# Conditioned top-2 mixture-of-experts feed-forward layer with clamped gated activation

A Trainium2 kernel in raw Bass, and a series of changes to it. Each change is traced through the code, then its result is given.

The kernel conditions x group by group with a matrix product and a Gelu, computes router logits, and lets VectorE choose two experts per token and a row in the buffer xs for each pair. GpSimd scatters the rows into xs with indirect DMAs; the expert loop then runs over pairs of 128-row blocks, loading them into yg, transposing, multiplying by the owning expert's weights and scattering the results to rs. For precision each weight chunk is split in two: ScalarE copies wgu_raw or wd_raw into the FP32R high part and counts on s_whi, and an in-place subtraction turns the raw buffer into the low part and counts on s_wlo. Every engine has its own program under nc.Block, and only explicit semaphore waits order one engine against another.

## The inputs

The reference program's inputs, by name, type and shape:

~~~text
x: float32 [2, 1024, 256]
fside_Bx1x1024x16_0: float32 [2, 1, 256, 16]
cond_1024: float32 [2, 256]
L0_cond_W: float32 [256, 256]
L0_cond_fc_bias: float32 [256]
L0_ffn_router_weight: float32 [256, 16]
L0_ffn_gate_up_proj: float32 [16, 256, 256]
L0_ffn_gate_up_proj_bias: float32 [16, 256]
L0_ffn_down_proj: float32 [16, 128, 256]
L0_ffn_down_proj_bias: float32 [16, 256]
~~~

## The kernel

This version passes the check below. Parts that the changes do not touch are left out, as marked.

~~~python
import math
import concourse.bass as bass
from concourse import mybir
from contextlib import ExitStack
FP32 = mybir.dt.float32
FP32R = mybir.dt.float32r
BF16 = mybir.dt.bfloat16
U32 = mybir.dt.uint32
I32 = mybir.dt.int32
ALU = mybir.AluOpType
ACT = mybir.ActivationFunctionType
AX = mybir.AxisListType
ALPHA, LIMIT = 1.702, 7.0
GLU_MAX = LIMIT / (1.0 + math.exp(-ALPHA * LIMIT))
def adaln_moe_ffn(nc, x, fside, cond, cond_w, fc_bias, router_w, gate_up, gate_up_bias, down, down_bias, out):
    P = 128
    B, S, H = x.shape
    R = fside.shape[3]
    E, _, F2 = gate_up.shape
    INTER = F2 // 2
    TOPK = 2
    T = B * S
    NT = T // P
    HC = H // P
    GT = 4
    NG = NT // GT
    GPB = NG // B
    NB = T * TOPK // P + E - 1
    EARLY = 8
    SOON = 16
    CLASSES = 5
    V = CLASSES * E
    PARTS_READ = 3
    PAIRS = -(-NB // 2)
    STORES = 4
    YG = 16
    RES = 8
    REGION = T + P
    DUMMY = E * REGION
    XROWS = DUMMY + P
    WCOLS = 1024
    GU_CHUNKS = E * HC * F2 // WCOLS
    CHUNKS = GU_CHUNKS + E * H // WCOLS
    WARM_START, WARM_W, WARM_RANKS, WARM_SIZE, WARM_TABLE, WARM_EXPERTS = 11, 4, 8, 8, 8, 20
    PARTS = ("hi", "lo")
    RW = H + 2
    PAD_ROWS = 4
    SKIP = T * TOPK
    x_v = x.rearrange("b (t p) h -> p (b t) h", p=P)
    out_v = out.rearrange("b (t p) h -> p (b t) h", p=P)
    xs = nc.dram_tensor("dispatched", (XROWS, RW), FP32, kind="Internal").ap()
    rs = nc.dram_tensor("pair_results", (T * TOPK, H), FP32, kind="Internal").ap()
    rs_v = rs.rearrange("(t p k) h -> p t k h", p=P, k=TOPK)
    ctx = ExitStack()
    with ctx:
        def sb(name, shape, dt=FP32):
            return ctx.enter_context(nc.sbuf_tensor(name, shape, dt))
        def sem(name):
            return ctx.enter_context(nc.semaphore(name))
        x_sb = sb("x_sb", [P, NT, H])
        fs_nat = sb("fs_nat", [P, B, HC, R])
        fcb = sb("fcb", [P, HC])
        cnd = sb("cnd", [P, B, HC])
        rw = sb("rw", [P, HC, E])
        wgu_raw = sb("wgu_raw", [P, E * HC * F2])
        wd_raw = sb("wd_raw", [P, E * H])
        wgu = {"hi": sb("wgu_hi", [P, E * HC * F2], FP32R), "lo": wgu_raw[:, :].bitcast(FP32R)}
        wd = {"hi": sb("wd_hi", [P, E * H], FP32R), "lo": wd_raw[:, :].bitcast(FP32R)}
        braw = sb("braw", [E, 2, F2])
        bsplit = {part: sb(f"bsplit_{part}", [E, 2, F2], FP32R) for part in PARTS}
        gub = sb("gub", [P, F2], FP32R)
        bias_of = sb("bias_of", [P, NB], FP32R)
        pick = sb("pick", [V, P])
        dnb = sb("dnb", [P, H], FP32R)
# ... lines 75 to 81 left out
        ebase = sb("ebase", [P, E])
        iota_blk = sb("iota_blk", [V, NB])
        iota_row = sb("iota_row", [V, NB])
        iota_cnt = sb("iota_cnt", [V, 2, NT])
        late = sb("late", [V, CLASSES + 1])
# ... lines 87 to 123 left out
        base = sb("base", [V, 1])
        started = sb("started", [V, NB])
        owner = sb("owner", [V, NB])
        rowown = sb("rowown", [V, NB])
        table = sb("table", [1, 2, NB], I32)
        ends = sb("ends", [1, E], I32)
        early_sum = sb("early_sum", [1, 1])
        wait_early = sb("wait_early", [1, 2], I32)
        filled = sb("filled", [1, PARTS_READ, STORES])
        landed = sb("landed", [1, PARTS_READ, STORES], I32)
        blk_e = sb("blk_e", [P, NB])
        yg = sb("yg", [P, YG, RW])
        second = sb("second", [P, 4])
        idx = sb("idx", [P, NB], U32)
        ygT = {part: sb(f"ygT_{part}", [P, 2, 2, HC, P], FP32R) for part in PARTS}
        glu, up1, act = (room[:, n, :].rearrange("p (b j f) -> p b j f", b=2, j=2) for n in range(3))
        actT = {part: sb(f"actT_{part}", [P, 2, 2, P], FP32R) for part in PARTS}
        res = sb("res", [P, RES, H])
        spare = sb("spare", [P, T], FP32)
        xT = yg[:, :, :].rearrange("p a b -> p (a b)")[:, 0:2 * HC * GT * P].rearrange(
            "p (b c s) -> p b c s", b=2, c=HC)
        yT = res[:, :, :].rearrange("p a b -> p (a b)").rearrange("p (b c s) -> p b c s", b=2, c=HC)
        yrow_room = yrow[:, :, :].rearrange("p t h -> p (t h)")
        back_room = [yrow_room[:, 0:GT * TOPK * H], yrow_room[:, GT * TOPK * H:2 * GT * TOPK * H], spare[:, :],
                     yrow_room[:, 0:GT * TOPK * H]]
        back = [r.rearrange("p (t k h) -> p t k h", t=GT, k=TOPK) for r in back_room]
        bank = [ctx.enter_context(nc.psum_tensor(f"bank{i}", [P, 512], FP32)) for i in range(8)]
        s_ident0 = sem("s_ident0")
        s_ident = sem("s_ident")
        s_const = sem("s_const")
        s_pad = sem("s_pad")
        s_dest = sem("s_dest")
        s_side_in = sem("s_side_in")
        s_w_in = sem("s_w_in")
        s_bias_in = sem("s_bias_in")
        s_router_in = sem("s_router_in")
        s_x = [sem(f"s_x{g}") for g in range(NG)]
        s_w = [sem(f"s_w{n}") for n in range(CHUNKS)]
        s_whi = sem("s_whi")
        s_wlo = sem("s_wlo")
        s_bsplit = sem("s_bsplit")
        s_dnb0 = sem("s_dnb0")
        s_dnb = sem("s_dnb")
        s_ups = sem("s_ups")
        s_gub0 = sem("s_gub0")
        s_gub = sem("s_gub")
        s_wT_ps = sem("s_wT_ps")
        s_wT = sem("s_wT")
        s_side_ps = sem("s_side_ps")
        s_eb = sem("s_eb")
        s_dummy = sem("s_dummy")
        s_fsT_ps = sem("s_fsT_ps")
        s_fsT = sem("s_fsT")
        s_weff = sem("s_weff")
        s_cbias = sem("s_cbias")
        s_xT_ps = sem("s_xT_ps")
        s_xT = sem("s_xT")
        s_xT_act = sem("s_xT_act")
        s_cond = sem("s_cond")
        s_yT = sem("s_yT")
        s_lg_ps = sem("s_lg_ps")
        s_lg = sem("s_lg")
# ... lines 186 to 202 left out
        s_table = sem("s_table")
        s_blk_e = sem("s_blk_e")
        s_landed = sem("s_landed")
        s_yg = [sem(f"s_yg{n}") for n in range(YG // 2)]
# ... lines 207 to 245 left out
        block = ctx.enter_context(nc.Block())
        def need(eng, semaphore, value):
            if value > 0:
                eng.wait_ge(semaphore, value)
        def table_values(engine, row, start, n, top_value):
            return nc.values_load_multi_w_load_instructions(
                row[0:1, start:start + n], engines=[engine], min_val=0, max_val=top_value,
                skip_runtime_bounds_check_because="the table's rows and experts come from counts that sum to "
                                                  "the number of pairs, whatever the inputs")[1]
        halves = [[range(t, t + GT // 2) for t in (g * GT, g * GT + GT // 2)] for g in range(NG)]
        def in_pair(p):
            return min(2, NB - 2 * p)
        SUM_AT = {PAIRS - 5 + n: (n // 2, n % 2) for n in range(NG)}
        STORE_AT = {p + 1: 2 * n for n, p in enumerate(SUM_AT)}
        def chunk(tiles, n):
            gu, dn = tiles
            return gu[:, n * WCOLS:(n + 1) * WCOLS] if n < GU_CHUNKS else \
                dn[:, (n - GU_CHUNKS) * WCOLS:(n - GU_CHUNKS + 1) * WCOLS]
        @block.sync
        def _(sp):
            sp.dma_start(fs_nat[:, :, :, :], fside.rearrange("b a (c p) r -> p (b a) c r", p=P)).then_inc(s_side_in, 16)
            sp.dma_start(w_nat[:, :, :], cond_w.rearrange("(c p) i -> p c i", p=P)).then_inc(s_w_in, 16)
            def load_x(g):
                sp.dma_start(x_sb[:, g * GT:(g + 1) * GT, :], x_v[:, g * GT:(g + 1) * GT, :]).then_inc(s_x[g], 16)
            def load_weights(n):
                if n < GU_CHUNKS:
                    e, ne = n * WCOLS // (HC * F2), WCOLS // (HC * F2)
                    sp.dma_start(chunk((wgu_raw, wd_raw), n).rearrange("p (e c f) -> p (e c) f", c=HC, f=F2),
                                 gate_up[e:e + ne, :, :].rearrange("e (c p) f -> p (e c) f", p=P)).then_inc(s_w[n], 16)
                else:
                    e, ne = (n - GU_CHUNKS) * WCOLS // H, WCOLS // H
                    sp.dma_start(chunk((wgu_raw, wd_raw), n).rearrange("p (e h) -> p e h", h=H),
                                 down[e:e + ne, :, :].rearrange("e p h -> p e h")).then_inc(s_w[n], 16)
# ... lines 279 to 301 left out
            for n, part in enumerate(PARTS):
                sp.dma_start(gub[n * E:(n + 1) * E, :].bitcast(FP32),
                             bsplit[part][:, 0, :].bitcast(FP32)).then_inc(s_gub, 16)
            sp.wait_ge(s_dnb0, 1)
            for n, part in enumerate(PARTS):
                sp.dma_start(dnb[n * E:(n + 1) * E, :].bitcast(FP32),
                             bsplit[part][:, 1, :].bitcast(FP32)).then_inc(s_dnb, 16)
            sp.wait_ge(s_dummy, 16)
            sp.wait_ge(s_table, 1)
            end_rows = table_values(mybir.EngineType.SP, ends, 0, E, XROWS - P)
            for e in range(E):
                sp.dma_start(xs[bass.ds(end_rows[e], P), :].rearrange("(a b) c -> a b c", b=PAD_ROWS),
                             pad[:, :, :]).then_inc(s_pads, 16)
            def load_blocks(lo, hi):
                rows = table_values(mybir.EngineType.SP, table[0:1, 0, :], lo, hi - lo, XROWS - P)
                for r in range(lo, hi):
                    if r >= YG and r % 4 == 0:
                        sp.wait_ge(s_idx, (r - YG) // 4 + 1)
                    sp.dma_start(yg[:, r % YG, :], xs[bass.ds(rows[r - lo], P), :]).then_inc(s_yg[r % YG // 2], 16)
            rows_landed = sp.value_load(wait_early[0:1, 1:2], min_val=1, max_val=2)
            for g in range(NG - 1):
# ... lines 323 to 328 left out
            def results_stored(n):
                wanted = [sp.value_load(landed[0:1, n, u:u + 1], min_val=16, max_val=32 * -(-PAIRS // STORES))
                          for u in range(STORES)]
                for u in range(STORES):
                    sp.wait_ge(s_stored[u], wanted[u])
            def read_back(g):
                for h in range(2):
                    sp.dma_start(back[g][:, 2 * h:2 * h + 2, :, :],
                                 rs_v[:, g * GT + 2 * h:g * GT + 2 * h + 2, :, :]).then_inc(s_back[g][h], 16)
# ... lines 338 to 349 left out
        def _(pool):
            nc.gpsimd.memset(ident[:, :], 0.0).then_inc(s_ident0, 1)
            pool.wait_ge(s_ident0, 1)
            nc.gpsimd.affine_select(out=ident[:, :], in_=ident[:, :], compare_op=ALU.not_equal, fill=1.0,
                                    base=0, pattern=[[-1, P]], channel_multiplier=1).then_inc(s_ident, 1)
            nc.gpsimd.memset(pad[:, :, 0:H], 0.0).then_inc(s_pad, 1)
            nc.gpsimd.memset(pad[:, :, H:H + 1], float(SKIP)).then_inc(s_pad, 1)
            nc.gpsimd.memset(pad[:, :, H + 1:RW], -1.0).then_inc(s_pad, 1)
            def iota(where, **kw):
                return nc.gpsimd.iota(where, allow_small_or_imprecise_dtypes=True, **kw)
# ... lines 360 to 363 left out
            iota(yrow[:, :, H], pattern=[[TOPK * P, NT]], base=0, channel_multiplier=TOPK).then_inc(s_dest, 1)
            pool.wait_ge(s_const, 1)
            nc.gpsimd.affine_select(out=tri[:, :], in_=tri[:, :], compare_op=ALU.is_gt, fill=0.0,
                                    base=0, pattern=[[1, P]], channel_multiplier=-1).then_inc(s_const, 1)
# ... lines 368 to 375 left out
            nc.gpsimd.memset(parts[:, :, :], 0.0).then_inc(s_const, 1)
            iota(iota_blk[:, :], pattern=[[1, NB]], base=0, channel_multiplier=0).then_inc(s_const, 1)
            iota(iota_row[:, :], pattern=[[P, NB]], base=0, channel_multiplier=0).then_inc(s_const, 1)
            iota(iota_cnt[:, 0, :], pattern=[[P, NT]], base=P - 1, channel_multiplier=0).then_inc(s_const, 1)
            iota(iota_cnt[:, 1, :], pattern=[[P, NT]], base=0, channel_multiplier=0).then_inc(s_const, 1)
            iota(expert, pattern=[[0, 1]], base=0, channel_multiplier=1).then_inc(s_const, 1)
            pool.wait_ge(s_const, 17)
            nc.gpsimd.affine_select(out=before[:, :], in_=before[:, :], compare_op=ALU.is_gt, fill=0.0,
                                    base=0, pattern=[[1, V]], channel_multiplier=-1).then_inc(s_const, 1)
# ... lines 385 to 388 left out
            for c in range(CLASSES):
                if c:
                    pool.wait_ge(s_const, 20 + c)
                nc.gpsimd.affine_select(out=pick[:, 0:2 * E], in_=pick[:, 0:2 * E], compare_op=ALU.not_equal, fill=1.0,
                                        base=-c * E, pattern=[[0, 2], [-1, E]],
                                        channel_multiplier=1).then_inc(s_const, 1)
            nc.gpsimd.tensor_tensor(of_class[:, 0:CLASSES], late[:, 0:CLASSES], late[:, 1:CLASSES + 1],
                                    ALU.subtract).then_inc(s_const, 1)
            nc.gpsimd.tensor_scalar(upto[:, :], late[:, CLASSES + 1 - PARTS_READ:CLASSES + 1], -1.0, 1.0,
                                    ALU.mult, ALU.add).then_inc(s_const, 1)
            nc.gpsimd.tensor_tensor(vtmp, late[:, 1:2], late[:, 2:3], ALU.add).then_inc(s_const, 1)
            nc.gpsimd.tensor_tensor(vtmp2, late[:, 3:4], late[:, 4:5], ALU.add).then_inc(s_const, 1)
            pool.wait_ge(s_const, 29)
            nc.gpsimd.tensor_tensor(parts[:, 0, 0:1], of_class[:, 0:1], of_class[:, 2:3], ALU.subtract).then_inc(s_const, 1)
            nc.gpsimd.tensor_tensor(parts[:, 0, 1:CLASSES], of_class[:, 1:CLASSES], of_class[:, 2:CLASSES + 1],
                                    ALU.subtract).then_inc(s_const, 1)
            nc.gpsimd.tensor_tensor(parts[:, 1, 0:1], of_class[:, 1:2], of_class[:, 2:3], ALU.add).then_inc(s_const, 1)
            nc.gpsimd.tensor_scalar(parts[:, 1, 1:CLASSES], of_class[:, 2:CLASSES + 1], 1.0, None,
                                    ALU.mult).then_inc(s_const, 1)
            nc.gpsimd.tensor_tensor(vtmp, vtmp, vtmp2, ALU.add).then_inc(s_const, 1)
            pool.wait_ge(s_const, 34)
            nc.gpsimd.tensor_scalar(vtmp, vtmp, float(-E), None, ALU.mult).then_inc(s_const, 1)
            pool.wait_ge(s_const, 35)
            nc.gpsimd.tensor_tensor(expert, expert, vtmp, ALU.add).then_inc(s_const, 1)
            pool.wait_ge(s_const, 36)
            nc.gpsimd.tensor_scalar(row0, expert, float(REGION), float(-DUMMY), ALU.mult, ALU.add).then_inc(s_const, 1)
            pool.wait_ge(s_dest, 1)
            for g in range(NG):
                pool.wait_ge(s_slot, g + 1)
                for h in range(2):
                    pool.wait_ge(s_yn, 2 * g + h + 1)
                    for t in halves[g][h]:
                        for k in range(TOPK):
                            nc.gpsimd.indirect_dma_start(
                                out=xs, out_offset=bass.IndirectOffsetOnAxis(ap=slot[:, t, k:k + 1], axis=0),
                                in_=yrow[:, t, :], in_offset=None).then_inc(s_disp[g], 16)
            for g in range(NG):
                pool.wait_ge(s_disp[g], 16 * TOPK * GT)
            pool.wait_ge(s_pads, 16 * E)
            pool.sem_inc(s_rows, 1)
            last_row = pool.to_reg(SKIP - 1)
            for p in range(PAIRS):
                pool.wait_ge(s_idx, p // 2 + 1)
                pool.wait_ge(s_res, p + 1)
                for n in range(2 * p, 2 * p + in_pair(p)):
                    nc.gpsimd.indirect_dma_start(
                        out=rs, out_offset=bass.IndirectOffsetOnAxis(ap=idx[:, n:n + 1], axis=0),
                        in_=res[:, n % RES, :], in_offset=None,
                        bounds_check=last_row, oob_is_err=False).then_inc(s_stored[p % STORES], 16)
        @block.scalar
        def _(act_e):
# ... lines 440 to 448 left out
            def weights_hi(n):
                act_e.wait_ge(s_w[n], 16)
                nc.scalar.activation(chunk((wgu["hi"], wd["hi"]), n), chunk((wgu_raw, wd_raw), n),
                                     ACT.Copy).then_inc(s_whi, 1)
            def gelu(g, oc):
                act_e.wait_ge(s_cond, g * HC + oc + 1)
                if g >= 2 and oc == 0:
                    act_e.wait_ge(s_yn_ps, 2 * (g - 1))
                nc.scalar.activation(yT[:, g % 2, oc, :], cond_ps[oc][:, :], ACT.Gelu,
                                     bias=cbias[:, g // GPB, oc:oc + 1]).then_inc(s_yT, 1)
            def rows_by_token(g):
                for h in range(2):
                    act_e.wait_ge(s_yn_ps, 2 * g + h + 1)
                    t = g * GT + 2 * h
                    nc.scalar.activation(yrow[:, t:t + 2, 0:H], yn_ps[h], ACT.Copy).then_inc(s_yn, 1)
            def copy_xT(g):
                for c in range(HC):
                    act_e.wait_ge(s_xT_ps, g * HC + c + 1)
                    nc.scalar.activation(xT[:, g % 2, c, :], xT_ps[c][:, :], ACT.Copy).then_inc(s_xT_act, 1)
# ... lines 468 to 495 left out
            def load_early(*blocks):
                for r in blocks:
                    act_e.dma_start(yg[:, r, :], xs[bass.ds(rows[r], P), :]).then_inc(s_yg[r // 2], 16)
            def y_hi(p):
                b, n = p % 2, in_pair(p)
                act_e.wait_ge(s_ygT_ps, p + 1)
                need(act_e, s_gu, p - 1)
                nc.scalar.activation(ygT["hi"][:, b, 0:n], ygT_ps[b][:, 0:n], ACT.Copy).then_inc(s_yhi, 1)
            def act_hi(p):
                b, n = p % 2, in_pair(p)
                act_e.wait_ge(s_actT_ps, p + 1)
                need(act_e, s_dn, p - 1)
                nc.scalar.activation(actT["hi"][:, b, 0:n, :], actT_ps[:, 0:n, :], ACT.Copy).then_inc(s_ahi, 1)
            def gelu_sigmoid(p):
                b, n = p % 2, in_pair(p)
                act_e.wait_ge(s_gu, p + 1)
                need(act_e, s_act, p - 1)
                nc.scalar.activation(glu[:, b, 0:n], gu_ps[b][:, 0:n, 0:F2:2],
                                     ACT.Gelu_apprx_sigmoid).then_inc(s_glu, 1)
            def copy_res(p):
                b, n = p % 2, in_pair(p)
                act_e.wait_ge(s_dn, p + 1)
                need(act_e, s_stored[p % STORES], 32 * (p // STORES))
                at = 2 * p % RES
                nc.scalar.activation(res[:, at:at + n, :], dn_ps[b][:, 0:n, :], ACT.Copy).then_inc(s_res, 1)
            def store_sums(t):
                act_e.wait_ge(s_sum, t + 2)
                act_e.dma_start(out_v[:, t:t + 2, :], x_sb[:, t:t + 2, :]).then_inc(s_out, 16)
# ... lines 524 to 546 left out
        def _(pe):
            def warm_up(n, free):
                for _ in range(n):
                    nc.tensor.transpose(free[:, 0:P], ident[:, :], ident[:, :])
# ... lines 551 to 564 left out
            def side_product(b):
                pe.wait_ge(s_fsT, 2)
                for ic in range(HC):
                    last = nc.tensor.matmul(bank[6 + b][:, ic * H:(ic + 1) * H], fsTs[:, b, ic * P:(ic + 1) * P],
                                            fsT[:, b, :], start=True, stop=True)
                last.then_inc(s_side_ps, 1)
            def xT_copied(g, c):
                if g == 0:
                    pe.wait_ge(*((s_xT, 1), (s_xT_act, 1))[c])
                elif g == 1:
                    pe.wait_ge(s_xT, 2 + c)
                else:
                    pe.wait_ge(s_xT_act, 2 + (g - 2) * HC + c)
            def transpose_x(g):
                pe.wait_ge(s_x[g], 16)
                for c in range(HC):
                    if g >= 1:
                        xT_copied(g - 1, c)
                    for q in range(GT):
                        last = nc.tensor.transpose(xT_ps[c][:, q * P:(q + 1) * P],
                                                   x_sb[:, g * GT + q, c * P:(c + 1) * P], ident[:, :])
                    last.then_inc(s_xT_ps, 1)
            def cond_product(g, oc):
                if oc == 0:
                    for c in range(HC):
                        xT_copied(g, c)
                if g >= 1:
                    pe.wait_ge(s_yT, (g - 1) * HC + oc + 1)
                for ic in range(HC):
                    last = nc.tensor.matmul(cond_ps[oc][:, :], weff[:, g // GPB, ic, oc * P:(oc + 1) * P],
                                            xT[:, g % 2, ic, :], start=(ic == 0), stop=(ic == HC - 1))
                last.then_inc(s_cond, 1)
            def logits(g):
                pe.wait_ge(s_yT, (g + 1) * HC)
                if g >= 1:
                    pe.wait_ge(s_lg, g)
                for q in range(GT):
                    for c in range(HC):
                        last = nc.tensor.matmul(lg_ps[:, q, :], yT[:, g % 2, c, q * P:(q + 1) * P], rw[:, c, :],
                                                start=(c == 0), stop=(c == HC - 1))
                last.then_inc(s_lg_ps, 1)
            def y_by_token(g):
                for h in range(2):
                    if g >= 1:
                        pe.wait_ge(s_yn, 2 * (g - 1) + h + 1)
                    for j in range(2):
                        q = 2 * h + j
                        for c in range(HC):
                            last = nc.tensor.transpose(yn_ps[h][:, j, c * P:(c + 1) * P],
                                                       yT[:, g % 2, c, q * P:(q + 1) * P], ident[:, :])
                    last.then_inc(s_yn_ps, 1)
            def expert_counts(column, groups):
                for n, g in enumerate(groups):
                    nc.tensor.matmul(cnt_ps[:, column:column + 1],
                                     gsum[:, g, :, :].rearrange("p c e -> p (c e)"), ones_b[:, 0:1],
                                     start=(n == 0), stop=(n == len(groups) - 1))
# ... lines 621 to 640 left out
            def room_for_soon():
                pe.wait_ge(s_fill, 1)
                nc.tensor.matmul(cap_ps, before_e[:, :], fillable[:, :], start=True, stop=False)
                nc.tensor.matmul(cap_ps, of_class[:, 0:1].broadcast_to([V, V]), early, start=False,
                                 stop=True).then_inc(s_cap, 1)
# ... lines 646 to 682 left out
            TERMS = (("hi", "hi"), ("hi", "lo"), ("lo", "hi"))
            owners = {}
            def transpose_y(p):
                pe.wait_ge(s_yg[p % (YG // 2)], 32 * (p // (YG // 2)) + 16 * in_pair(p))
                for j in range(in_pair(p)):
                    for c in range(HC):
                        last = nc.tensor.transpose(ygT_ps[p % 2][:, j, c, :], yg[:, (2 * p + j) % YG, c * P:(c + 1) * P],
                                                   ident[:, :])
                last.then_inc(s_ygT_ps, 1)
            def gate_up_product(p):
                pe.wait_ge(s_ylo, p + 1)
                for j in range(in_pair(p)):
                    e = owners[2 * p + j]
                    nc.tensor.matmul(gu_ps[p % 2][:, j, :],
                                     bias_of[:, 2 * p + j:2 * p + j + 1].broadcast_to([P, P]), gub[:, :],
                                     start=True, stop=False)
                    for c in range(HC):
                        for n, (yp, wp) in enumerate(TERMS):
                            last = nc.tensor.matmul(gu_ps[p % 2][:, j, :], ygT[yp][:, p % 2, j, c, :],
                                                    wgu[wp][:, bass.ds(e * (HC * F2) + c * F2, F2)],
                                                    start=False, stop=(c == HC - 1 and n == len(TERMS) - 1))
                last.then_inc(s_gu, 1)
            def transpose_act(p):
                pe.wait_ge(s_act, p + 1)
                need(pe, s_alo, p)
                for j in range(in_pair(p)):
                    last = nc.tensor.transpose(actT_ps[:, j, :], act[:, p % 2, j, :], ident[:, :])
                last.then_inc(s_actT_ps, 1)
            def down_product(p):
                pe.wait_ge(s_alo, p + 1)
                need(pe, s_res, p - 1)
                for j in range(in_pair(p)):
                    e = owners[2 * p + j]
                    nc.tensor.matmul(dn_ps[p % 2][:, j, :],
                                     bias_of[:, 2 * p + j:2 * p + j + 1].broadcast_to([P, P]), dnb[:, :],
                                     start=True, stop=False)
                    for n, (ap, wp) in enumerate(TERMS):
                        last = nc.tensor.matmul(dn_ps[p % 2][:, j, :], actT[ap][:, p % 2, j, :],
                                                wd[wp][:, bass.ds(e * H, H)],
                                                start=False, stop=(n == len(TERMS) - 1))
                last.then_inc(s_dn, 1)
            pe.wait_ge(s_table, 1)
            warm_up(WARM_EXPERTS, bank[3])
            transpose_y(0)
            pe.wait_ge(s_gub, 32)
            pe.wait_ge(s_blk_e, 1)
            pe.wait_ge(s_wlo, GU_CHUNKS)
            for p in range(PAIRS):
                if p % 4 == 0:
                    n = min(8, NB - 2 * p)
                    for i, value in enumerate(table_values(mybir.EngineType.PE, table[0:1, 1, :], 2 * p, n, E - 1)):
                        owners[2 * p + i] = value
                if p + 1 < PAIRS:
                    transpose_y(p + 1)
                gate_up_product(p)
                if p >= 1:
                    transpose_act(p - 1)
                if p == 2:
                    pe.wait_ge(s_wlo, CHUNKS)
                    pe.wait_ge(s_dnb, 32)
                if p >= 2:
                    down_product(p - 2)
            down_product(PAIRS - 2)
            transpose_act(PAIRS - 1)
            down_product(PAIRS - 1)
        @block.vector
        def _(dve):
            own_steps = [0]
            def after(ins):
                own_steps[0] += 1
                ins.then_inc(s_v, 1)
                dve.wait_ge(s_v, own_steps[0])
            dve.wait_ge(s_fsT, 1)
            nc.vector.tensor_scalar(fsTs[:, :, :], fsT[:, :, :], 1.0 / (H * R), None, ALU.mult).then_inc(s_fsT, 1)
            def add_side(b):
                dve.wait_ge(s_side_ps, b + 1)
                dve.wait_ge(s_wT, 1)
                nc.vector.tensor_tensor(weff[:, b, :, :], bank[6 + b][:, :].rearrange("p (c h) -> p c h", c=HC),
                                        wT[:, :, :], ALU.add).then_inc(s_weff, 1)
            def split_biases():
                dve.wait_ge(s_eb, 32)
                ups = braw[:, 0, 1:F2:2]
                nc.vector.tensor_scalar(ups, ups, 1.0, None, ALU.add).then_inc(s_ups, 1)
                dve.wait_ge(s_ups, 1)
                nc.vector.tensor_copy(bsplit["hi"][:, :, :], braw[:, :, :]).then_inc(s_bsplit, 1)
                dve.wait_ge(s_bsplit, 1)
                nc.vector.tensor_tensor(bsplit["lo"][:, :, :], braw[:, :, :], bsplit["hi"][:, :, :].bitcast(FP32),
                                        ALU.subtract).then_inc(s_bsplit, 1)
            def weights_lo(*chunks):
                for n in chunks:
                    dve.wait_ge(s_whi, n + 1)
                    nc.vector.tensor_tensor(chunk((wgu["lo"], wd["lo"]), n), chunk((wgu_raw, wd_raw), n),
                                            chunk((wgu["hi"], wd["hi"]), n).bitcast(FP32),
                                            ALU.subtract).then_inc(s_wlo, 1)
            def copy_xT(g):
                for c in range(HC if g else 1):
                    dve.wait_ge(s_xT_ps, g * HC + c + 1)
                    nc.vector.tensor_copy(xT[:, g % 2, c, :], xT_ps[c][:, :]).then_inc(s_xT, 1)
            def choose(g):
                ts = slice(g * GT, (g + 1) * GT)
                dve.wait_ge(s_lg_ps, g + 1)
                nc.vector.tensor_copy(lg[:, ts, :], lg_ps).then_inc(s_lg, 1)
                dve.wait_ge(s_lg, g + 1)
                for t in range(g * GT, (g + 1) * GT):
                    last = nc.vector.max(top[:, t, :], lg[:, t, :])
                after(last)
                for t in range(g * GT, (g + 1) * GT):
                    last = nc.vector.max_index(topi[:, t, :], top[:, t, :], lg[:, t, :])
                after(last)
                if g >= 1:
                    dve.wait_ge(s_rank, g)
                after(nc.vector.tensor_tensor(
                    mask[:, :, :, :], topi[:, ts, 0:TOPK].unsqueeze(3).broadcast_to([P, GT, TOPK, E]),
                    iota_e[:, :].unsqueeze(1).unsqueeze(1).broadcast_to([P, GT, TOPK, E]), ALU.is_equal))
                after(nc.vector.tensor_tensor(multi[:, :, :], mask[:, :, 0, :], mask[:, :, 1, :], ALU.add))
                with nc.allow_low_precision("counts up to 8 are exact"):
                    nc.vector.tensor_reduce(
                        gsum[:, g, :, :],
                        multi[:, :, :].rearrange("p t e -> p e t").unsqueeze(1).broadcast_to([P, CLASSES, E, GT]),
                        axis=AX.X, op=ALU.add).then_inc(s_gsum, 1)
                nc.vector.tensor_copy(yrow[:, ts, H + 1], topi[:, ts, 1])
            def add_region(g):
                dve.wait_ge(s_rank, g + 1)
                after(nc.vector.tensor_tensor(rbase[:, :, :], rank_ps,
                                              ebase[:, :].unsqueeze(1).broadcast_to([P, GT, E]), ALU.add))
            def write_slots(g):
                ts = slice(g * GT, (g + 1) * GT)
                after(nc.vector.tensor_tensor(prod[:, :, :, :], mask[:, :, :, :],
                                              rbase[:, :, :].unsqueeze(2).broadcast_to([P, GT, TOPK, E]), ALU.mult))
                with nc.allow_low_precision("row numbers are integers below 2^24"):
                    nc.vector.tensor_reduce(slot[:, ts, :], prod[:, :, :, :], axis=AX.X, op=ALU.add).then_inc(s_slot, 1)
            def place(g):
                add_region(g)
                write_slots(g)
            add_side(0)
            copy_xT(0)
            dve.wait_ge(s_bias_in, 16 * (1 + B))
            for b in range(B):
                last = nc.vector.tensor_tensor(cbias[:, b, :], cnd[:, b, :], fcb[:, :], ALU.add)
            last.then_inc(s_cbias, 1)
            add_side(1)
            dve.wait_ge(s_const, 37)
            weights_lo(0)
            copy_xT(1)
            weights_lo(1)
            choose(0)
            place(0)
            dve.wait_ge(s_yT, 4)
            weights_lo(2, 3)
            choose(1)
            place(1)
            def blocks_of(column, out):
                after(nc.vector.tensor_copy(cnt[:, column:column + 1], cnt_ps[:, column:column + 1]))
                after(nc.vector.tensor_scalar(over[:, :, :], iota_cnt[:, :, :], cnt[:, column:column + 1], None, ALU.is_lt))
                return nc.vector.tensor_reduce(out, over[:, :, :], axis=AX.X, op=ALU.add)
            blocks_of(0, half[:, :]).then_inc(s_blocks, 1)
            split_biases()
            weights_lo(4)
            choose(2)
            weights_lo(5)
            place(2)
            after(blocks_of(1, bounds[:, 2:4]))
            after(nc.vector.tensor_scalar(room_left[:, :], before_ps, -1.0, float(EARLY), ALU.mult, ALU.add))
            after(nc.vector.scalar_tensor_tensor(early, room_left[:, :], 0.0, half[:, 0:1], ALU.max, ALU.min))
            nc.vector.tensor_tensor(fillable[:, :], to_half, early, ALU.subtract).then_inc(s_fill, 1)
            weights_lo(6)
            choose(3)
            nc.vector.tensor_tensor(ldif[:, :], top[:, :, 0], top[:, :, 1], ALU.subtract).then_inc(s_ldif, 1)
            dve.wait_ge(s_cap, 1)
            dve.wait_ge(s_fill, 1)
            after(nc.vector.tensor_scalar(room_left[:, :], cap_ps, -1.0, float(SOON), ALU.mult, ALU.add))
            after(nc.vector.scalar_tensor_tensor(soon, room_left[:, :], 0.0, fillable[:, :], ALU.max, ALU.min))
            nc.vector.scalar_tensor_tensor(to_half, early, soon, half[:, 1:2], ALU.add, ALU.max)
            dve.wait_ge(s_rank, NG)
            after(nc.vector.tensor_copy(cnt[:, 2:3], cnt_ps[:, 2:3]))
            after(nc.vector.tensor_scalar(over[:, 1, :], iota_cnt[:, 1, :], cnt[:, 2:3], None, ALU.is_lt))
            after(nc.vector.tensor_reduce(all_blocks, over[:, 1, :], axis=AX.X, op=ALU.add))
            after(nc.vector.tensor_tensor(pieces[:, :, :], parts[:, :, :],
                                          bounds[:, :].unsqueeze(1).broadcast_to([V, 2, CLASSES]), ALU.mult))
            nc.vector.tensor_reduce(size_low[:, :], pieces[:, :, :], axis=AX.X, op=ALU.add).then_inc(s_size, 1)
            dve.wait_ge(s_size, 1)
            after(nc.vector.scalar_tensor_tensor(low, low, float(P), row0, ALU.mult, ALU.add))
            add_region(3)
            dve.wait_ge(s_pre, 1)
            after(nc.vector.tensor_copy(cexc[:, :], pre_ps))
            nc.vector.tensor_tensor(cinc[:, :], cexc[:, :], size, ALU.add)
            nc.vector.scalar_tensor_tensor(base[:, :], cexc[:, :], float(-P), low, ALU.mult, ALU.add)
            after(nc.vector.tensor_scalar(started[:, :], iota_blk[:, :], cexc[:, 0:1], None, ALU.is_ge))
            after(nc.vector.scalar_tensor_tensor(owner[:, :], iota_blk[:, :], cinc[:, 0:1], started[:, :],
                                                 ALU.is_lt, ALU.mult))
            nc.vector.scalar_tensor_tensor(rowown[:, :], iota_row[:, :], base[:, 0:1], owner[:, :],
                                           ALU.add, ALU.mult).then_inc(s_own, 1)
            write_slots(3)
            nc.vector.tensor_scalar(wait_early[:, 0:1], early_ps[:, 0:1], float(EARLY), 1.0, ALU.is_lt, ALU.add)
            after(nc.vector.tensor_reduce(early_sum[:, :], early_ps, axis=AX.X, op=ALU.add))
            nc.vector.tensor_scalar(wait_early[:, 1:2], early_sum[:, :], float(SOON), 1.0, ALU.is_lt, ALU.add)
            dve.wait_ge(s_tab_ps, 1)
            nc.vector.tensor_scalar(table[0:1, 0, :], row_ps, float(DUMMY), None, ALU.add).then_inc(s_rows, 1)
            nc.vector.tensor_tensor(ends[:, :], ends_ps, ebase[0:1, :], ALU.add)
            nc.vector.tensor_copy(table[0:1, 1, :], exp_ps).then_inc(s_table, 1)
            nc.vector.tensor_copy(bias_of[:, :], bias_of_ps)
            after(nc.vector.tensor_reduce(
                filled[:, :, :], has_ps.rearrange("p n (i u s) -> p n u i s", u=STORES, s=2)[:, :, :, :, 0],
                axis=AX.X, op=ALU.add))
            nc.vector.tensor_copy(blk_e[:, :], blk_e_ps).then_inc(s_blk_e, 1)
            after(nc.vector.tensor_scalar(filled[:, :, :], filled[:, :, :], 32.0, None, ALU.mult))
            nc.vector.tensor_copy(landed[:, :, 0:STORES - 1], filled[:, :, 0:STORES - 1])
            nc.vector.tensor_scalar(landed[:, :, STORES - 1:], filled[:, :, STORES - 1:],
                                    16.0 * sum(in_pair(p) for p in range(STORES - 1, PAIRS, STORES)), None,
                                    ALU.min).then_inc(s_landed, 1)
            weights_lo(7, 8)
            weights_lo(*range(9, CHUNKS))
            def y_lo(p):
                b, n = p % 2, in_pair(p)
                dve.wait_ge(s_yhi, p + 1)
                nc.vector.tensor_tensor(ygT["lo"][:, b, 0:n], ygT_ps[b][:, 0:n], ygT["hi"][:, b, 0:n].bitcast(FP32),
                                        ALU.subtract).then_inc(s_ylo, 1)
            def act_lo(p):
                b, n = p % 2, in_pair(p)
                dve.wait_ge(s_ahi, p + 1)
                nc.vector.tensor_tensor(actT["lo"][:, b, 0:n, :], actT_ps[:, 0:n, :],
                                        actT["hi"][:, b, 0:n, :].bitcast(FP32), ALU.subtract).then_inc(s_alo, 1)
            def result_rows(p):
                at, end = 2 * p, min(2 * p + 4, NB)
                rows = yg[:, at % YG:at % YG + end - at, :]
                after(nc.vector.tensor_tensor(second[:, 0:end - at], rows[:, :, H + 1], blk_e[:, at:end], ALU.is_equal))
                nc.vector.tensor_tensor(idx[:, at:end], second[:, 0:end - at], rows[:, :, H], ALU.add).then_inc(s_idx, 1)
            def activate(p):
                b, n = p % 2, in_pair(p)
                dve.wait_ge(s_glu, p + 1)
                nc.vector.tensor_scalar(up1[:, b, 0:n], gu_ps[b][:, 0:n, 1:F2:2], 1.0 - LIMIT, 1.0 + LIMIT,
                                        ALU.max, ALU.min).then_inc(s_up1, 1)
                dve.wait_ge(s_up1, p + 1)
                need(dve, s_actT_ps, p - 1)
                nc.vector.scalar_tensor_tensor(act[:, b, 0:n], glu[:, b, 0:n], GLU_MAX, up1[:, b, 0:n],
                                               ALU.min, ALU.mult).then_inc(s_act, 1)
            def add_results(g, h):
                tokens = halves[g][h]
# ... lines 921 to 946 left out
_INS = ["x", "fside_Bx1x1024x16_0", "cond_1024", "L0_cond_W", "L0_cond_fc_bias", "L0_ffn_router_weight",
        "L0_ffn_gate_up_proj", "L0_ffn_gate_up_proj_bias", "L0_ffn_down_proj", "L0_ffn_down_proj_bias"]
def kernel(**inputs):
# ... lines 950 to 954 left out
    for name in _INS:
        a = np.ascontiguousarray(inputs[name])
        arrays[f"in_{name}"] = a
        args.append(nc.dram_tensor(f"in_{name}", a.shape, mybir.dt.from_np(a.dtype), kind="ExternalInput").ap())
    shape = inputs["x"].shape
    out = nc.dram_tensor("out", shape, FP32, kind="ExternalOutput").ap()
# ... lines 961 to 964 left out
~~~

## The check

Each version is built for the chip and then run in the instruction-level simulator with its race detector on. The run must end, and the outputs must be finite and agree with the reference within bounds. A version can fail by a data race (a PSUM bank conflict among them), a semaphore race, a deadlock, NaN or inf, wrong values, a read of memory that it has not written, or a refusal by the build. The simulator fills memory that was never written with NaN and refuses most reads of bytes that still belong to an earlier tile.

## Change 1, to the kernel above

~~~diff
--- before.py
+++ after.py
@@ -41,6 +41,7 @@
     WCOLS = 1024
     GU_CHUNKS = E * HC * F2 // WCOLS
     CHUNKS = GU_CHUNKS + E * H // WCOLS
+    POOL_CHUNKS = 2
     WARM_START, WARM_W, WARM_RANKS, WARM_SIZE, WARM_TABLE, WARM_EXPERTS = 11, 4, 8, 8, 8, 20
     PARTS = ("hi", "lo")
     RW = H + 2
@@ -161,6 +162,7 @@
         s_w = [sem(f"s_w{n}") for n in range(CHUNKS)]
         s_whi = sem("s_whi")
         s_wlo = sem("s_wlo")
+        s_wlo_pool = sem("s_wlo_pool")
         s_bsplit = sem("s_bsplit")
         s_dnb0 = sem("s_dnb0")
         s_dnb = sem("s_dnb")
@@ -412,6 +414,14 @@
             nc.gpsimd.tensor_tensor(expert, expert, vtmp, ALU.add).then_inc(s_const, 1)
             pool.wait_ge(s_const, 36)
             nc.gpsimd.tensor_scalar(row0, expert, float(REGION), float(-DUMMY), ALU.mult, ALU.add).then_inc(s_const, 1)
+            for n in range(POOL_CHUNKS):
+                pool.wait_ge(s_whi, n + 1)
+                for part in range(4):
+                    cols = slice(part * WCOLS // 4, (part + 1) * WCOLS // 4)
+                    nc.gpsimd.tensor_tensor(chunk((wgu["lo"], wd["lo"]), n)[:, cols],
+                                            chunk((wgu_raw, wd_raw), n)[:, cols],
+                                            chunk((wgu["hi"], wd["hi"]), n)[:, cols].bitcast(FP32),
+                                            ALU.subtract).then_inc(s_wlo_pool, 1)
             pool.wait_ge(s_dest, 1)
             for g in range(NG):
                 pool.wait_ge(s_slot, g + 1)
@@ -726,7 +736,8 @@
             transpose_y(0)
             pe.wait_ge(s_gub, 32)
             pe.wait_ge(s_blk_e, 1)
-            pe.wait_ge(s_wlo, GU_CHUNKS)
+            pe.wait_ge(s_wlo, GU_CHUNKS - POOL_CHUNKS)
+            pe.wait_ge(s_wlo_pool, 4 * POOL_CHUNKS)
             for p in range(PAIRS):
                 if p % 4 == 0:
                     n = min(8, NB - 2 * p)
@@ -738,7 +749,7 @@
                 if p >= 1:
                     transpose_act(p - 1)
                 if p == 2:
-                    pe.wait_ge(s_wlo, CHUNKS)
+                    pe.wait_ge(s_wlo, CHUNKS - POOL_CHUNKS)
                     pe.wait_ge(s_dnb, 32)
                 if p >= 2:
                     down_product(p - 2)
@@ -822,9 +833,7 @@
             last.then_inc(s_cbias, 1)
             add_side(1)
             dve.wait_ge(s_const, 37)
-            weights_lo(0)
             copy_xT(1)
-            weights_lo(1)
             choose(0)
             place(0)
             dve.wait_ge(s_yT, 4)
~~~

The change moves the low-part subtraction of weight chunks 0 and 1 from the vector engine to GpSimd, in four column slices each, counted on s_wlo_pool. Two things are to be checked: whether the tensor engine's waits on s_wlo and s_wlo_pool together cover every chunk that gate_up_product and down_product read, and whether each slice overwrites wgu_raw only after weights_hi has read it.

`wgu["lo"]` is `wgu_raw` bitcast to FP32R, so a gate-up chunk is ready once its subtraction completes. GpSimd takes chunks 0 and 1 in four slices each and raises s_wlo_pool 8 times; `pe.wait_ge(s_wlo_pool, 4 * POOL_CHUNKS)` asks for all 8. The vector engine takes chunks 2, 3, 4 and so on in ascending order, one increment each. `GU_CHUNKS - POOL_CHUNKS` on s_wlo therefore means chunks 2 to GU_CHUNKS - 1, and `CHUNKS - POOL_CHUNKS`, awaited at p == 2 before the first down_product, means all the rest. Nothing that PE reads is left uncounted.

weights_hi(n) reads the raw chunk and raises s_whi when it completes. The GpSimd loop waits for `n + 1`, the threshold with which weights_lo guarded the same chunk. The slices are columns 0–255, 256–511, 512–767 and 768–1023, so none reads another's output. The loop follows the row0 instruction, which brings s_const to the 37 that VectorE awaits. The dispatch behind it already depended on s_whi reaching 2, through choose(0) and s_slot, so no circle of waits arises.

Verdict: it passes the check.

Result: the version passed the check.

## Change 2, on top of change 1

This one passes the check and is taken as given; a later change starts from it.

~~~diff
--- before.py
+++ after.py
@@ -731,7 +731,11 @@
                                                 wd[wp][:, bass.ds(e * H, H)],
                                                 start=False, stop=(n == len(TERMS) - 1))
                 last.then_inc(s_dn, 1)
+            def load_owners(lo, hi):
+                for r, value in enumerate(table_values(mybir.EngineType.PE, table[0:1, 1, :], lo, hi - lo, E - 1), lo):
+                    owners[r] = value
             pe.wait_ge(s_table, 1)
+            load_owners(0, 24)
             warm_up(WARM_EXPERTS, bank[3])
             transpose_y(0)
             pe.wait_ge(s_gub, 32)
@@ -739,10 +743,8 @@
             pe.wait_ge(s_wlo, GU_CHUNKS - POOL_CHUNKS)
             pe.wait_ge(s_wlo_pool, 4 * POOL_CHUNKS)
             for p in range(PAIRS):
-                if p % 4 == 0:
-                    n = min(8, NB - 2 * p)
-                    for i, value in enumerate(table_values(mybir.EngineType.PE, table[0:1, 1, :], 2 * p, n, E - 1)):
-                        owners[2 * p + i] = value
+                if p and 2 * p % 24 == 0:
+                    load_owners(2 * p, min(2 * p + 24, NB))
                 if p + 1 < PAIRS:
                     transpose_y(p + 1)
                 gate_up_product(p)
~~~

## Change 3, on top of change 2

~~~diff
--- before.py
+++ after.py
@@ -835,7 +835,9 @@
             last.then_inc(s_cbias, 1)
             add_side(1)
             dve.wait_ge(s_const, 37)
+            weights_lo(0)
             copy_xT(1)
+            weights_lo(1)
             choose(0)
             place(0)
             dve.wait_ge(s_yT, 4)
~~~

The change adds weights_lo(0) and weights_lo(1) to the vector engine's sequence before choose(0), while GpSimd's loop over POOL_CHUNKS and the load_owners code stay as they are. Two things are to be checked: whether the s_wlo values that the tensor engine awaits still stand for completed chunks, and whether the in-place subtraction on wgu_raw happens once per chunk with no unordered second writer.

VectorE now raises s_wlo for chunks 0, 1, 2, 3 and onward, while `pe.wait_ge(s_wlo, GU_CHUNKS - POOL_CHUNKS)` was counted for a sequence that starts at chunk 2. The threshold is met after chunk GU_CHUNKS - 3, two chunks short. PE's reads of those two are still held by `pe.wait_ge(s_ylo, p + 1)`: y_lo is defined behind the last weights_lo call, and VectorE's queue is a strict FIFO. load_owners reads only `table`, so it neither adds to nor removes from this order.

Chunks 0 and 1 of wgu_raw are now subtracted in place by two engines. GpSimd waits for s_whi at n + 1 and subtracts in place in slices of 256 columns; weights_lo(n) waits for the same value and subtracts in place over 1024. s_wlo_pool is awaited by PE alone, GpSimd never waits on s_wlo, and the 37 on s_const is reached by row0, in front of GpSimd's loop. Once ScalarE has finished chunk 0, both engines may start, and GpSimd's first slice reads wgu_raw with nothing ordering it against VectorE's write. A column subtracted twice ends as raw minus two high parts.

Verdict: it fails with a data race.

Result: the version failed with a data race.

~~~text
RaceCondition: Single-core race (core 0)
READ(wgu_raw) without proper synchronization with prior op WRITE(wgu_raw) which is DVE instruction #7, but this READ is only synchronized with DVE instructions through #1.
Prior Instruction I-3705 : DVE TensorTensor wait:S[s_whi]>=1 out=[dt.float32r@wgu_raw_set:[[8192, 128], [1, 1024]]] in=[dt.float32@wgu_raw_set:[[8192, 128], [1, 1024]], dt.float32@wgu_hi_set:[[8192, 128], [1, 1024]]] op=AluOpType.subtract  update:S[s_wlo]++1
Current Instruction I-705 :  PL TensorTensor wait:S[s_whi]>=1 out=[dt.float32r@wgu_raw_set:[[8192, 128], [1, 256]]] in=[dt.float32@wgu_raw_set:[[8192, 128], [1, 256]], dt.float32@wgu_hi_set:[[8192, 128], [1, 256]]] op=AluOpType.subtract  update:S[s_wlo_pool]++1
~~~

## Change 4, on top of change 1

~~~diff
--- before.py
+++ after.py
@@ -736,8 +736,7 @@
             transpose_y(0)
             pe.wait_ge(s_gub, 32)
             pe.wait_ge(s_blk_e, 1)
-            pe.wait_ge(s_wlo, GU_CHUNKS - POOL_CHUNKS)
-            pe.wait_ge(s_wlo_pool, 4 * POOL_CHUNKS)
+            pe.wait_ge(s_wlo, GU_CHUNKS)
             for p in range(PAIRS):
                 if p % 4 == 0:
                     n = min(8, NB - 2 * p)
~~~

The change replaces the tensor engine's two waits before the expert loop, on s_wlo and s_wlo_pool, with one wait for s_wlo to reach GU_CHUNKS. Two things are to be checked: whether the vector engine's increments reach that count without depending on the expert loop, and whether GpSimd's writes to chunks 0 and 1 of wgu["lo"] are ordered before gate_up_product reads them.

In the version it starts from, VectorE subtracts chunks 2 to CHUNKS - 1, which gives CHUNKS - 2 increments on s_wlo. The GU_CHUNKS-th comes from chunk GU_CHUNKS + 1, a down chunk. All weights_lo calls stand before the definition of y_lo, and gate_up_product(0) waits for s_ylo, so every one of these increments precedes the first expert product anyway. So none of them waits for an expert product.

Chunks 0 and 1 are written by GpSimd, whose 8 completions go to s_wlo_pool. With its line gone, no instruction waits on that semaphore. The remaining waits before the loop, s_table, s_yg in transpose_y(0), s_gub, s_blk_e and s_wlo, carry no completion of these slices. The dispatch DMAs and the `pool.sem_inc(s_rows, 1)` that GpSimd issues later are no substitute: the Trainium skill's page on PSUM says that the sequencer waits only for earlier instructions to be dispatched, and its GPSIMD page says that completion gates only what waits on the instruction's semaphore. In the term ("hi", "lo"), gate_up_product indexes `wgu["lo"]` by a register e, and each chunk holds two experts, so experts 0 to 3 lie in GpSimd's chunks. That read of wgu_raw races with GpSimd's first slice.

Verdict: it fails with a data race.

Result: the version failed with a data race.

~~~text
RaceCondition: Single-core race (core 0)
READ(wgu_raw) without proper synchronization with prior op WRITE(wgu_raw) which is Pool instruction #51, but this READ is only synchronized with Pool instructions through #50.
Prior Instruction I-705 :  PL TensorTensor wait:S[s_whi]>=1 out=[dt.float32r@wgu_raw_set:[[8192, 128], [1, 256]]] in=[dt.float32@wgu_raw_set:[[8192, 128], [1, 256]], dt.float32@wgu_hi_set:[[8192, 128], [1, 256]]] op=AluOpType.subtract  update:S[s_wlo_pool]++1
Current Instruction I-1700 :  PE Matmult out=[dt.float32@bank2_set:[[512, 128], [1, 256]]] in=[dt.float32r@wgu_raw_set:R[PE_tmp_1698][[8192, 128], [1, 256]], dt.float32r@ygT_hi_set:[[1024, 128], [1, 128]]] start_tensor_calc=False stop_tensor_calc=False tile_size=(128, 128) tile_position=(0, 0) 
~~~
